# A change to a kernel

A Trainium2 kernel in raw Bass. Each change is traced through the code before it is run; then its result is given, and at the end why.

## The inputs

The reference program's inputs, by name, type and shape:

~~~text
x: float32 [384, 1024]
src: int32 [12288]
dst: int32 [12288]
edge_type_5: int32 [12288]
L0_gnn_edge_type_weights: float32 [4]
L0_gnn_wq: float32 [1024, 1024]
L0_gnn_bq: float32 [1024]
L0_gnn_wk: float32 [1024, 1024]
L0_gnn_bk: float32 [1024]
L0_gnn_wv: float32 [1024, 1024]
L0_gnn_bv: float32 [1024]
L0_gnn_wiq: float32 [1024, 1024]
L0_gnn_biq: float32 [1024]
L0_gnn_wik: float32 [1024, 1024]
L0_gnn_bik: float32 [1024]
L0_gnn_wiv: float32 [1024, 1024]
L0_gnn_biv: float32 [1024]
L0_gnn_wo: float32 [1024, 1024]
L0_gnn_bo: float32 [1024]
L0_mix_wq: float32 [1024, 1024]
L0_mix_wk: float32 [1024, 1024]
L0_mix_wv: float32 [1024, 1024]
L0_mix_wo: float32 [1024, 1024]
L0_mix_bo: float32 [1024]
L0_ffn_expert_sel: float32 [32, 1024]
L0_ffn_keys: float32 [32, 1024, 512]
L0_ffn_values: float32 [32, 512, 1024]
~~~

## The kernel

This version passes the check below. Parts that the changes do not touch are left out, as marked.

~~~python
from contextlib import ExitStack
import concourse.bass as bass
from concourse import mybir
F32 = mybir.dt.float32
FR = mybir.dt.float32r
BF16 = mybir.dt.bfloat16
F16 = mybir.dt.float16
I32 = mybir.dt.int32
U32 = mybir.dt.uint32
ACT = mybir.ActivationFunctionType
ALU = mybir.AluOpType
AX_X = mybir.AxisListType.X
P = 128
N = 384
NT = N // P
D = 1024
DC = D // P
H = 16
HD = D // H
E = 12288
EC = E // P
LAYERS = EC // 2
NE = 32
ES = 512
EF = ES // P
TOPK = 4
HALF = 512
SLOTS_MAX = (N * TOPK) // P + NE - 1
PAIRS_MIN, PAIRS_MAX = NE // 2, (SLOTS_MAX + 1) // 2
SLOTS = 2 * PAIRS_MAX + 1
FAR = 4096.0
NEG = -1.0e30
EPS_LN = 1e-5
EPS_MIX = 1e-6
RAW = 4
SUB = 4
RING = 5
XRAW = 8
XSUB = 8
XLEAD = 4
LEAD = 3
PROJ = [("mq", "F"), ("mk", "T"), ("mv", "T"), ("v", "F"), ("mo", "T"), ("q", "F"), ("v2", "T"),
        ("k", "F"), ("q2", "F"), ("k2", "F"), ("o", "T")]
CHUNKS = 4 * len(PROJ)
SUBS = 2 * CHUNKS
COLS = ["bq", "bk", "bv", "biq", "bik"]
CONSTS_AT = [("ident", P), ("after", P), ("ones", P), ("pair", P), ("iota", N), ("layer", EC), ("own", 2 * NT), ("first", NE)]
N_CONST = 6
N_ROWS = 3
def plan_jobs():
    names = ["xT0", "xT1", "mq0", "dup0", "mq1", "dup1", "mk0", "dup2", "mk1", "dup3", "mv0", "dup4",
             "mv1", "dup5", "lin", "edge0", "v0", "mix0", "edge1", "mix1", "v1", "mix2", "mT0", "mT1", "mo0", "mo1",
             "q0", "q1", "v20", "v21", "k0", "k1", "q20", "q21", "k20", "k21", "att", "o0", "o1"]
    proj = [n for n, _ in PROJ]
    kind = dict(PROJ)
    jobs, bank, signalled, sub, at = {}, 0, 0, 0, 0
    for n in names:
        base = n[:-1]
        if base in proj:
            banks = 4 if kind[base] == "F" else NT
        else:
            banks = {"edge": NT, "at": 0, "li": 3, "mix": 3}.get(base, 4)
        subs = 4 if base in proj else 0
        jobs[n] = dict(set=at % 2, first=bank, signals=signalled, banks=banks, sub=sub, sub_end=sub + subs, kind=kind.get(base), base=base,
                       half=int(n[-1]) if n[-1].isdigit() else 0)
        bank += banks
        signalled += banks - 1 if subs or base == "edge" else banks
        sub += subs
        at += 1
    order = list(jobs)
    for k, n in enumerate(order):
        prev = order[k - 2] if k >= 2 else None
        jobs[n]["free"] = jobs[prev]["first"] + jobs[prev]["banks"] if prev else 0
    return jobs, order
def gps_layer_kernel(nc, x, edges, etw, W, cols, rows, selT, keys, values, C, xt_dram, out):
    jobs, order = plan_jobs()
    assert jobs["o1"]["sub_end"] == SUBS
    ctx = ExitStack()
    with ctx:
        def sb(name, shape, dt):
            return ctx.enter_context(nc.sbuf_tensor(name, shape, dt))
        def sem(name):
            return ctx.enter_context(nc.semaphore(name))
        arena0 = (nc.sbuf_base + 31) // 32 * 32
        arena = sb("arena", [P, 3 * 6144 + 3 * 3072 + NT * DC], F32)
        def at(name, shape, dt, off):
            return nc.alloc_sbuf_tensor_at(name, shape, dt, offset=arena0 + off)
        KB = 1024
        A0, A1, A2, F0, F1, F2 = 0, 24 * KB, 48 * KB, 72 * KB, 84 * KB, 96 * KB
        xnh, xnl = at("xnh", [P, DC, N], FR, A0), at("xnl", [P, DC, N], FR, A0 + 12 * KB)
        mah, mal = at("mah", [P, DC, N], FR, A1), at("mal", [P, DC, N], FR, A1 + 12 * KB)
        mbh, mbl = at("mbh", [P, DC, N], FR, A2), at("mbl", [P, DC, N], FR, A2 + 12 * KB)
        xn = at("xn", [P, NT, D], F32, F0)
        mq = at("mq", [P, DC, N], F32, F0)
        q2 = at("q2", [P, DC, N], F32, F0)
        mk = at("mk", [P, NT, D], F32, F1)
        kvks = at("kvks", [P, DC, P + 2], F32, F1)
        k2 = at("k2", [P, DC, N], F32, F1)
        mv = at("mv", [P, NT, DC, P + 1], F32, F2)
        v2 = at("v2", [P, NT, D], F32, F2)
        bo_b = at("bo_b", [P, D], F32, A2)
        mbo_b = at("mbo_b", [P, D], F32, A2 + 4 * KB)
# ... lines 103 to 154 left out
        ident, after, ones = cst["ident"], cst["after"], cst["ones"]
# ... lines 156 to 162 left out
        w4 = sb("w4", [P, 5, 4], F32)
# ... lines 164 to 171 left out
        ps = [ctx.enter_context(nc.psum_tensor(f"ps{b}", [P, 512], F32)) for b in range(8)]
        s_x = [sem(f"s_x{t}") for t in range(NT)]
# ... lines 174 to 180 left out
        s_free = sem("s_free")
# ... lines 182 to 187 left out
        s_xn = sem("s_xn")
        s_spl = sem("s_spl")
# ... lines 190 to 197 left out
        s_pt = sem("s_pt")
        s_pv = sem("s_pv")
        s_oh_hi = sem("s_oh_hi")
        s_o = sem("s_o")
# ... lines 202 to 210 left out
        s_ra = sem("s_ra")
# ... lines 212 to 226 left out
        att_units = H * NT
        att_free = jobs["att"]["first"]
        elu_banks = []
        def attention_act(act):
            units = H * NT
            for t in range(units + 7):
                u = t - 1
                if 0 <= u < units:
                    act.wait_ge(s_sm, u + 1)
                    if u >= RING:
                        act.wait_ge(s_t, u - RING + 1)
                    nc.scalar.activation(pr[:, u % RING, :], sm[:, u % RING, :], ACT.Exp, bias=mx[:, 1, u:u + 1],
                                         accum_out=mx[:, 2, u:u + 1]).then_inc(s_e, 1)
                u = t - 4
                if 0 <= u < units:
                    h, n = u // NT, u % NT
                    act.wait_ge(s_t, u + 1)
                    if h >= 2:
                        act.wait_ge(s_pv, h - 1)
                    nc.scalar.activation(pT[:, h % 2, :, n * P:(n + 1) * P],
                                         ps[3 + u % 3][:, 0:N].rearrange("p (c n) -> p c n", n=P), ACT.Copy).then_inc(s_pt, 1)
                u = t - 6
                if u >= 0 and u % NT == NT - 1:
                    h = u // NT
                    r = slice(HD * (h % 2), HD * (h % 2) + HD)
                    act.wait_ge(s_pv, h + 1)
                    nc.scalar.activation(mbh[r, h // 2, :], ps[6 + h % 2][r, 0:N], ACT.Copy).then_inc(s_oh_hi, 1)
        def edge_mask(link, t, stage):
# ... lines 255 to 264 left out
            else:
                own_t = cst["own"][:, t:t + 1]
                link(nc.vector.tensor_scalar(mtmp[:, :], cst["iota"][:, :], own_t, None, ALU.is_equal))
                link(nc.vector.tensor_scalar(mtyp[:, :], mtmp[:, :], w4[:, 4, 3:4], None, ALU.mult))
                link(nc.vector.memset(mdef[:, :], NEG))
                link(nc.vector.copy_predicated(mdef[:, :], mtmp[:, :].bitcast(U32), mtyp[:, :]))
                link(nc.vector.copy_predicated(mdef[:, :], code_t.bitcast(U32), mval[:, :]))
                link(nc.vector.tensor_copy(code_t, mdef[:, :]))
        def attention_dve(dve):
            units = H * NT
            for t in range(units + 7):
                if t < units:
                    u = t
                    dve.wait_ge(s_s, u + 1)
                    if u >= RING:
                        dve.wait_ge(s_e, u - RING + 1)
                    nc.vector.tensor_tensor_reduce(out=sm[:, u % RING, :], in0=ps[u % 3][:, 0:N], in1=mask[:, u % NT, :], scale=1.0,
                                                   scalar=-3.0e38, op0=ALU.add, op1=ALU.max, accum_out=mx[:, 0, u:u + 1])\
                        .then_inc(s_free, 1)
                    dve.wait_ge(s_free, att_free + u + 1)
                    nc.vector.tensor_scalar(mx[:, 1, u:u + 1], mx[:, 0, u:u + 1], -1.0, None, ALU.mult).then_inc(s_sm, 1)
                u = t - 2
# ... lines 287 to 291 left out
                u = t - 6
                if u >= 0 and u % NT == NT - 1:
                    h = u // NT
                    r = slice(HD * (h % 2), HD * (h % 2) + HD)
                    dve.wait_ge(s_oh_hi, h + 1)
                    nc.vector.tensor_tensor(mbl[r, h // 2, :], ps[6 + h % 2][r, 0:N], mbh[r, h // 2, :].bitcast(F32), ALU.subtract)\
                        .then_inc(s_o, 1)
        def attention_pe(pe):
            units = H * NT
            pe.wait_ge(s_free, att_free)
            for t in range(units + 6):
                if t < units:
                    h, n = t // NT, t % NT
                    r = slice(HD * (h % 2), HD * (h % 2) + HD)
                    if t >= 3:
                        pe.wait_ge(s_free, att_free + t - 2)
                    nc.tensor.matmul(ps[t % 3][:, 0:N], q2[r, h // 2, n * P:(n + 1) * P], k2[r, h // 2, :],
                                     start=True, stop=True).then_inc(s_s, 1)
                u = t - 4
                if 0 <= u < units:
                    pe.wait_ge(s_p, u + 1)
                    if u >= 3:
                        pe.wait_ge(s_pt, u - 2)
                    for c in range(NT):
                        last = nc.tensor.transpose(ps[3 + u % 3][:, c * P:(c + 1) * P], pr[:, u % RING, c * P:(c + 1) * P], ident[:, :])
                    last.then_inc(s_t, 1)
                u = t - 5
                if u >= 0 and u % NT == NT - 1:
                    h = u // NT
                    pe.wait_ge(s_pt, u + 1)
                    if h >= 2:
                        pe.wait_ge(s_o, h - 1)
                    for c in range(NT):
                        last = nc.tensor.matmul(ps[6 + h % 2][:, 0:N], v2[:, c, (h // 2) * P:(h // 2 + 1) * P], pT[:, h % 2, c, :],
                                                start=(c == 0), stop=(c == NT - 1))
                    last.then_inc(s_pv, 1)
        block = ctx.enter_context(nc.Block())
        def bank_filled(eng, j, b):
            if b == j["banks"] - 1 and j["sub_end"] > j["sub"]:
                eng.wait_ge(s_used, j["sub_end"])
            elif b == j["banks"] - 1 and j["base"] == "edge":
                eng.wait_ge(s_ohu, (j["half"] + 1) * LAYERS)
            else:
                eng.wait_ge(s_bank, j["signals"] + b + 1)
        def load_done(c):
            return 16 * (c // RAW + 1)
        raw_of = [raw[:, r, :, :] for r in range(RAW)] + [t[:, :, :] for t in raw_x]
        wh_of = [wh[:, r, :, :] for r in range(SUB)] + [t[:, :, :] for t in wh_x]
        wl_of = [wl[:, r, :, :] for r in range(SUB)] + [t[:, :, :] for t in wl_x]
        def x_load_done(c, j):
            r = c % XRAW
            return 16 * ((CHUNKS // RAW if r < RAW else 0) + c // XRAW + 1) + 16 * j
        @block.sync
        def _(sp):
            for t in range(NT):
                sp.dma_start(acc[:, t, :], x[t * P:(t + 1) * P, :]).then_inc(s_x[t], 16)
            sp.wait_ge(s_const, 16 * N_CONST)
            for c in range(CHUNKS):
                if c >= RAW:
                    sp.wait_ge(s_lo, 2 * (c - RAW + 1))
                n = PROJ[c // 4][0]
                sp.dma_start(raw[:, c % RAW, :, :], W[n][c % 4]).then_inc(s_load[c % RAW], 16)
                if c == RAW - 1:
                    for to, n in ((bo_b, "bo"), (mbo_b, "mbo"), (biv_b, "biv")):
                        sp.dma_start(to[:, :], rows[n].to_broadcast([P, D])).then_inc(s_rows, 16)
            def expert_half(src_ap, e, half, c):
                sp.dma_start(raw_of[c % XRAW], src_ap[bass.ds(e, 1), half].rearrange("a p k n -> p (a k) n"))\
                    .then_inc(s_load[c % XRAW], 16)
            def expert_chunks(src_ap, e, c, j):
                for half in range(2):
                    sp.wait_ge(s_lo, SUBS + 2 * (c + half - XRAW + 1) + 16 * j)
                    expert_half(src_ap, e, half, c + half)
            for c, src_ap in enumerate((keys[0, 0], keys[0, 1], keys[1, 0], keys[1, 1], values[0, 0], values[0, 1], keys[2, 0], keys[2, 1])):
                if c < RAW:
# ... lines 366 to 371 left out
            def experts_of(j):
                return [sp.value_load(slotx[0:1, bass.ds(2 * j + q, 1)], min_val=0, max_val=NE - 1) for q in range(1, 5)]
            with sp.Fori(0, last - 1) as j:
                e = experts_of(j)
# ... lines 376 to 385 left out
        def _(pool):
            pool.wait_ge(s_rows, 16 * N_ROWS)
            pool.wait_ge(s_xn, NT)
            for t in range(NT):
                nc.gpsimd.tensor_tensor(acc[:, t, :], acc[:, t, :], bo_b[:, :], ALU.add).then_inc(s_pch, 1)
                pool.wait_ge(s_pch, t + 1)
            for t in range(NT):
                nc.gpsimd.tensor_tensor(acc[:, t, :], acc[:, t, :], mbo_b[:, :], ALU.add).then_inc(s_bias, 1)
            def pool_wait(s, value):
                pool.wait_ge(s, value)
                pool.sem_inc(s_seen, 1)
            def gather(s, p, count):
                nc.gpsimd.tensor_copy(gcol[p][:, :], gidx[:, bass.ds(s, 1)]).then_inc(s_pch, 1)
                pool_wait(s_pch, count)
                nc.gpsimd.indirect_dma_start(xg[p][:, :], None, xt_dram, bass.IndirectOffsetOnAxis(gcol[p][:, :].bitcast(U32), 0),
                                             bounds_check=N - 1, oob_is_err=False).then_inc(s_g[p], 16)
            def pool_slot(j, p, count, ahead):
# ... lines 403 to 410 left out
                nc.gpsimd.indirect_dma_start(out, bass.IndirectOffsetOnAxis(pcol[:, :].bitcast(U32), 0), ysb[p][:, :], None,
                                             bounds_check=N - 1, oob_is_err=False, compute_op=ALU.add).then_inc(s_sc, 16)
                pool_wait(s_sc, 16 * s + 16)
                pool.sem_inc(s_scd, 1)
# ... lines 415 to 433 left out
        def _(act):
            act.dma_start(ei[:, :, :], edges).then_inc(s_const, 16)
            act.dma_start(call[:, :], C["all"]).then_inc(s_const, 16)
            act.dma_start(w4[:, 0, :], etw.to_broadcast([P, 4])).then_inc(s_const, 16)
            act.dma_start(col[:, :, :], cols).then_inc(s_const, 16)
            act.dma_start(iotah[:, :], C["iotah"]).then_inc(s_const, 16)
# ... lines 440 to 442 left out
            def link(ins):
                chain[0] += 1
                ins.then_inc(s_ach, 1)
                act.wait_ge(s_ach, chain[0])
            def split(upto):
                for s in range(done[0], min(upto, SUBS)):
                    c = s // 2
                    act.wait_ge(s_load[c % RAW], load_done(c))
                    if s >= SUB:
                        act.wait_ge(s_used, s - SUB + 1)
                    nc.scalar.activation(wh[:, s % SUB], raw[:, c % RAW, 2 * (s % 2):2 * (s % 2) + 2, :], ACT.Copy)\
                        .then_inc(s_hi, 1)
                done[0] = max(done[0], min(upto, SUBS))
            def bank_of(j, b):
                return ps[4 * j["set"] + b]
            colno = {n: k for k, n in enumerate(COLS)}
            bias_of = {"v": "bv", "q": "bq", "k": "bk"}
            into = {"v": mah, "q": mbh, "k": mah}
            ahi = [0]
            act.wait_ge(s_spl, 1)
            link(nc.scalar.activation(w4[:, 2, :], w4[:, 1, :], ACT.Exp, scale=-1.0))
            nc.scalar.activation(w4[:, 3, :], w4[:, 2, :], ACT.Ln, bias=1.0).then_inc(s_ra, 1)
            split(2)
            for name in order:
                j = jobs[name]
                if name == "att":
                    attention_act(act)
                    continue
                split(j["sub_end"] + LEAD)
                oh_ = int(name[-1]) if name[-1].isdigit() else 0
                for b in range(j["banks"]):
                    pb = bank_of(j, b)
                    if b == 1:
                        split(j["sub_end"] + LEAD + 1)
                    base = j["base"]
                    if base in ("xT", "mT"):
                        bank_filled(act, j, b)
                        if name == "mT0" and b == 0:
                            act.wait_ge(s_bias, NT)
                        nc.scalar.activation((xnh if base == "xT" else mbh)[:, 4 * oh_ + b, :], pb[:, 0:N], ACT.Copy).then_inc(s_ahi, 1)
                    elif base in into:
                        bank_filled(act, j, b)
                        o = 4 * oh_ + b
                        nc.scalar.activation(into[base][:, o, :], pb[:, 0:N], ACT.Identity,
                                             bias=col[:, colno[bias_of[base]], o:o + 1]).then_inc(s_ahi, 1)
                    elif base in ("mq", "mk"):
                        width = N if base == "mq" else HALF
                        bank_filled(act, j, b)
                        if len(elu_banks) >= 2:
                            act.wait_ge(s_free, elu_banks[-2] + 1)
                        t = etmp[:, len(elu_banks) % 2, 0:width]
                        link(nc.scalar.activation(t, pb[:, 0:width], ACT.Relu, scale=-1.0))
                        nc.scalar.activation(t, t, ACT.Exp, scale=-1.0).then_inc(s_ahi, 1)
                        elu_banks.append(j["first"] + b)
            act.wait_ge(s_free, jobs["o1"]["first"] + jobs["o1"]["banks"] + att_units)
            for t in range(NT):
                act.dma_start(out[t * P:(t + 1) * P, :], acc[:, t, :]).then_inc(s_out, 16)
# ... lines 500 to 502 left out
            def split_expert(k, j):
                c = k // 2
                act.wait_ge(s_load[c % XRAW], x_load_done(c, j))
                if k >= XSUB or k < SUB:
                    act.wait_ge(s_used, SUBS + k + 1 - (XSUB if k >= XSUB else SUB) + 16 * j)
                nc.scalar.activation(wh_of[k % XSUB], raw_of[c % XRAW][:, 2 * (k % 2):2 * (k % 2) + 2, :], ACT.Copy)\
                    .then_inc(s_hi, 1)
# ... lines 510 to 514 left out
            act.wait_ge(s_r_t, 1)
            nc.scalar.activation(gates[:, :, :], ps[2][:, 0:NT * NE].rearrange("p (t e) -> p t e", e=NE), ACT.Exp,
                                 scale=-1.0).then_inc(s_ra, 1)
            def x_hi(count, p):
                act.wait_ge(s_xT, count)
                for b in range(2):
                    ins = nc.scalar.activation(xgTh[p][:, 4 * b:4 * b + 4, :], ps[2 + b][:, :].rearrange("p (c t) -> p c t", t=P), ACT.Copy)
                ins.then_inc(s_xhi, 1)
            def h_out(used, s):
                act.wait_ge(s_used, used)
                nc.scalar.activation(hsb[:, :], ps[0][:, :], ACT.Relu, scale=tabf[:, 1, bass.ds(s, 1)]).then_inc(s_h, 1)
            def h_hi(count, p):
                act.wait_ge(s_hT, count)
                nc.scalar.activation(hTh[p][:, :, :], ps[1][:, :].rearrange("p (c t) -> p c t", t=P), ACT.Copy).then_inc(s_hhi, 1)
            def y_second(j, p, used):
                act.wait_ge(s_used, used)
                act.wait_ge(s_scd, 2 * j + p + 1)
                nc.scalar.activation(ysb[p][:, HALF:D], ps[5 + 2 * p][:, :], ACT.Copy).then_inc(s_ye1, 1)
# ... lines 533 to 563 left out
        def _(dve):
            chain = [0]
            def link(ins):
                chain[0] += 1
                ins.then_inc(s_dch, 1)
                dve.wait_ge(s_dch, chain[0])
            done = [0]
            def split(upto):
                for s in range(done[0], min(upto, SUBS)):
                    dve.wait_ge(s_hi, s + 1)
                    nc.vector.tensor_tensor(wl[:, s % SUB], raw[:, (s // 2) % RAW, 2 * (s % 2):2 * (s % 2) + 2, :],
                                            wh[:, s % SUB].bitcast(F32), ALU.subtract).then_inc(s_lo, 1)
                done[0] = max(done[0], min(upto, SUBS))
            def row_stats(t, k):
                link(nc.vector.bn_stats(stats[:, t, k, :], acc[:, t, k * 512:(k + 1) * 512]))
            def norms(out_tile, done_sem):
                for t in range(NT):
                    link(nc.vector.bn_aggr(mv2[:, t, 0:2], stats[:, t, :, :].rearrange("p a b -> p (a b)")))
                v, y, z = mv2[:, :, 1], mv2[:, :, 2], mv2[:, :, 3]
                link(nc.vector.tensor_scalar(v, v, EPS_LN, None, ALU.add))
                link(nc.vector.tensor_single_scalar(z.bitcast(I32), v.bitcast(I32), 1, ALU.logical_shift_right))
                link(nc.vector.tensor_scalar(y.bitcast(I32), z.bitcast(I32), -1.0, float(0x5F3759DF), ALU.mult, ALU.add))
                for _ in range(3):
                    link(nc.vector.tensor_tensor(z, y, y, ALU.mult))
                    link(nc.vector.tensor_tensor(z, z, v, ALU.mult))
                    link(nc.vector.tensor_scalar(z, z, -0.5, 1.5, ALU.mult, ALU.add))
                    link(nc.vector.tensor_tensor(y, y, z, ALU.mult))
                for t in range(NT):
                    nc.vector.tensor_scalar(out_tile[:, t, :], acc[:, t, :], mv2[:, t, 0:1], mv2[:, t, 2:3],
                                            ALU.subtract, ALU.mult).then_inc(done_sem, 1)
            dve.wait_ge(s_const, 16 * N_CONST)
            link(nc.vector.tensor_copy(ef[:, 0:3, :], ei[:, :, :]))
            nc.vector.scalar_tensor_tensor(ef[:, 3, :], ef[:, 0, :], float(N), ef[:, 1, :], ALU.mult, ALU.add).then_inc(s_key, 1)
            dve.wait_ge(s_key, 1)
            link(nc.vector.tensor_scalar(ei[:, 2, :], ef[:, 2, :], 3.0, None, ALU.add))
            link(nc.vector.tensor_single_scalar(ei[:, 2, :], ei[:, 2, :], 3, ALU.bitwise_and))
            link(nc.vector.tensor_tensor(ei[:, 2, :], ei[:, 2, :], cst["layer"][:, :], ALU.add))
            link(nc.vector.tensor_single_scalar(code[:, :].bitcast(I32), ei[:, 2, :], 23, ALU.logical_shift_left))
            nc.vector.scalar_tensor_tensor(w4[:, 1, :], w4[:, 0, :], -1.0, w4[:, 0, :], ALU.mult, ALU.max).then_inc(s_spl, 1)
            for t in range(NT):
                dve.wait_ge(s_x[t], 16)
                for k in range(2):
                    row_stats(t, k)
            norms(xn, s_xn)
            link(nc.vector.memset(mv[:, :, :, P], 1.0))
            dve.wait_ge(s_ra, 1)
            link(nc.vector.scalar_tensor_tensor(w4[:, 4, :], w4[:, 0, :], 0.0, w4[:, 3, :], ALU.max, ALU.add))
            colno = {n: k for k, n in enumerate(COLS)}
            bias_of = {"v": "bv", "q": "bq", "k": "bk", "q2": "biq", "k2": "bik"}
            parts = {"v": (mah, mal), "q": (mbh, mbl), "k": (mah, mal)}
            ahi = 0
            elus = 0
            decode_at = ["mT1", "mo0", "mo1", "q0", "q1", "v20", "v21", "k0", "k1"]
            for name in order:
                j = jobs[name]
                if name == "att":
                    attention_dve(dve)
                    continue
                if not name.startswith("xT"):
                    split(j["sub_end"] + LEAD)
                half = int(name[-1]) if name[-1].isdigit() else 0
                base = j["base"]
                if name.startswith("edge"):
                    for c in range(LAYERS):
                        g = half * LAYERS + c
                        if g >= 4:
                            dve.wait_ge(s_ohu, g - 3)
                        nc.vector.tensor_scalar(ohs[:, g % 4, :], iotah[:, :], ef[:, 0, g:g + 1], None, ALU.is_equal)
                        nc.vector.tensor_scalar(ohd[:, g % 4, :], iotah[:, :], ef[:, 1, g:g + 1], ef[:, 2, g:g + 1],
                                                ALU.is_equal, ALU.mult).then_inc(s_oh, 1)
                for b in range(j["banks"]):
                    if b == 1:
                        split(half if name.startswith("xT") else j["sub_end"] + LEAD + 1)
                    pb = ps[4 * j["set"] + b]
                    if name != "lin":
                        bank_filled(dve, j, b)
                    if name.startswith("dup"):
                        for q in range(4):
                            g = 16 * half + 4 * b + q
                            last = nc.vector.scalar_tensor_tensor(junk[:, :], pb[:, q * P:(q + 1) * P], ef[:, 3, g:g + 1],
                                                                  after[:, :], ALU.is_equal, ALU.mult, accum_out=dup[:, g:g + 1])
                            if q < 3:
                                link(last)
                        last.then_inc(s_free, 1)
                        dve.wait_ge(s_free, j["first"] + b + 1)
                        if name == "dup5" and b == 3:
                            link(nc.vector.scalar_tensor_tensor(ef[:, 2, :], dup[:, :], 0.5, code[:, :], ALU.is_lt, ALU.mult))
                    elif base in ("xT", "mT"):
                        hi, lo = (xnh, xnl) if base == "xT" else (mbh, mbl)
                        ahi += 1
                        dve.wait_ge(s_ahi, ahi)
                        nc.vector.tensor_tensor(lo[:, 4 * half + b, :], pb[:, 0:N], hi[:, 4 * half + b, :].bitcast(F32),
                                                ALU.subtract).then_inc(s_free, 1)
                    elif base in parts:
                        hi, lo = parts[base]
                        o = 4 * half + b
                        ahi += 1
                        dve.wait_ge(s_ahi, ahi)
                        nc.vector.scalar_tensor_tensor(lo[:, o, :], pb[:, 0:N], col[:, colno[bias_of[base]], o:o + 1],
                                                       hi[:, o, :].bitcast(F32), ALU.add, ALU.subtract).then_inc(s_free, 1)
                    elif base in ("mq", "mk"):
                        width = N if base == "mq" else HALF
                        to = mq[:, 4 * half + b, :] if base == "mq" else mk[:, b, half * HALF:(half + 1) * HALF]
                        t = etmp[:, elus % 2, 0:width]
                        ahi += 1
                        dve.wait_ge(s_ahi, ahi)
                        elus += 1
                        nc.vector.scalar_tensor_tensor(to, pb[:, 0:width], 0.0, t, ALU.max, ALU.add).then_inc(s_free, 1)
                    elif base in ("q2", "k2"):
                        o = 4 * half + b
                        to = q2 if base == "q2" else k2
                        nc.vector.tensor_scalar(to[:, o, :], pb[:, 0:N], col[:, colno[bias_of[base]], o:o + 1],
                                                float(HD) ** -0.5 if base == "q2" else 1.0, ALU.add, ALU.mult).then_inc(s_free, 1)
                    elif base == "mv":
                        nc.vector.tensor_copy(mv[:, b, 4 * half:4 * half + 4, 0:P], pb[:, :].rearrange("p (c e) -> p c e", e=P)).then_inc(s_free, 1)
                    elif base == "v2":
                        if half == 0 and b == 0:
                            dve.wait_ge(s_rows, 16 * N_ROWS)
                        cs = slice(half * HALF, (half + 1) * HALF)
                        nc.vector.tensor_tensor(v2[:, b, cs], pb[:, :], biv_b[:, cs], ALU.add).then_inc(s_free, 1)
                    elif base in ("mo", "o"):
                        cs = slice(half * HALF, (half + 1) * HALF)
                        nc.vector.tensor_tensor(acc[:, b, cs], pb[:, :], acc[:, b, cs], ALU.add).then_inc(s_free, 1)
                    elif name.startswith("edge"):
                        if half == 0:
                            nc.vector.tensor_copy(mask[:, b, :], pb[:, 0:N]).then_inc(s_free, 1)
                        else:
                            nc.vector.tensor_copy(mtmp[:, :], pb[:, 0:N]).then_inc(s_free, 1)
                            dve.wait_ge(s_free, j["first"] + b + 1)
                            link(nc.vector.copy_predicated(mask[:, b, :], mtmp[:, :].bitcast(U32), mtmp[:, :]))
                    elif name == "lin":
                        if b == 0:
                            bank_filled(dve, j, 2)
# ... lines 697 to 700 left out
                        for k in range(2):
                            last = nc.vector.tensor_scalar(kvks[:, 3 * b:3 * b + n, P + k], view[:, :, P], cst["pair"][:, k * HD:k * HD + 1],
                                                           None, ALU.mult)
                        last.then_inc(s_free, 1)
                    elif base == "mix":
                        n = min(3, DC - 3 * b)
# ... lines 707 to 710 left out
                        last = nc.vector.tensor_tensor(mixed[:, half, 3 * b * P:(3 * b + n) * P].rearrange("p (c k e) -> p c k e", k=2, e=HD),
                                                       view[:, :, 0:P].rearrange("p c (k e) -> p c k e", k=2),
                                                       inv.rearrange("p (c k) -> p c k", k=2)[:, :, :, None].to_broadcast([P, n, 2, HD]), ALU.mult)
                        last.then_inc(s_free, 1)
                        dve.wait_ge(s_free, j["first"] + b + 1)
                if name in decode_at:
                    edge_mask(link, decode_at.index(name) // 3, decode_at.index(name) % 3)
                if name == "o0":
                    for t in range(NT):
                        dve.wait_ge(s_free, j["first"] + t + 1 + att_units)
                        row_stats(t, 0)
                if name == "o1":
                    dve.wait_ge(s_free, j["first"] + j["banks"] + att_units)
            def split_expert(k, j):
                dve.wait_ge(s_hi, SUBS + k + 1 + 16 * j)
                nc.vector.tensor_tensor(wl_of[k % XSUB], raw_of[(k // 2) % XRAW][:, 2 * (k % 2):2 * (k % 2) + 2, :],
                                        wh_of[k % XSUB].bitcast(F32), ALU.subtract).then_inc(s_lo, 1)
# ... lines 728 to 736 left out
            def step(ins):
                rv[0] += 1
                ins.then_inc(s_rv, 1)
            def steps_done():
                dve.wait_ge(s_rv, rv[0])
            def rlink(ins):
                step(ins)
                steps_done()
# ... lines 745 to 747 left out
            rlink(nc.vector.memset(small[:, 2, :], 0.0))
            dve.wait_ge(s_ra, 2)
            rlink(nc.vector.tensor_scalar(gates[:, :, :], gates[:, :, :], 1.0, None, ALU.add))
            rlink(nc.vector.reciprocal(gates[:, :, :], gates[:, :, :]))
# ... lines 752 to 773 left out
            rlink(nc.vector.tensor_tensor(small[:, 5, :], small[:, 4, :], cst["first"][:, :], ALU.subtract))
            rlink(nc.vector.tensor_tensor(rank[:, :, :], ranks, cst["first"][:, None, :].to_broadcast([P, NT, NE]), ALU.add))
# ... lines 776 to 804 left out
            rlink(nc.vector.tensor_tensor(cmp[:, :, :], small[:, 3, None, :].to_broadcast([P, SLOTS - NE, NE]),
                                          iota[:, 0:SLOTS - NE, None].to_broadcast([P, SLOTS - NE, NE]), ALU.is_le))
            rlink(nc.vector.tensor_reduce(tabf[:, 0, NE:SLOTS], cmp[:, :, :], AX_X, ALU.add))
            rlink(nc.vector.tensor_scalar(slotx[:, NE:SLOTS], tabf[:, 0, NE:SLOTS], float(NE - 1), None, ALU.min))
            rlink(nc.vector.tensor_copy(slotx[:, 0:NE], iota[:, 0:NE]))
            rlink(nc.vector.tensor_scalar(slots[:, :], small[:, 3, NE - 1:NE], float(NE - 1), None, ALU.add))
            nc.vector.tensor_single_scalar(slots[:, :], slots[:, :], 1, ALU.logical_shift_right).then_inc(s_slots, 1)
            dve.wait_ge(s_slots, 1)
            dve.wait_ge(s_r, 3)
            tab = ps[2][:, 0:2 * SLOTS].rearrange("p (m s) -> p m s", s=SLOTS)
            step(nc.vector.tensor_scalar(gidx[:, :], tab[:, 0, :], -1.0, FAR, ALU.mult, ALU.add))
            step(nc.vector.tensor_copy(tabf[:, 1, :], tab[:, 1, :]))
            steps_done()
            dve.sem_inc(s_tab, 1)
            def x_lo(count, p):
                dve.wait_ge(s_xhi, count)
                for b in range(2):
                    ins = nc.vector.tensor_tensor(xgTl[p][:, 4 * b:4 * b + 4, :], ps[2 + b][:, :].rearrange("p (c t) -> p c t", t=P),
                                                  xgTh[p][:, 4 * b:4 * b + 4, :].bitcast(F32), ALU.subtract)
                ins.then_inc(s_xlo, 1)
            def h_lo(count, p):
                dve.wait_ge(s_hhi, count)
                nc.vector.tensor_tensor(hTl[p][:, :, :], ps[1][:, :].rearrange("p (c t) -> p c t", t=P),
                                        hTh[p][:, :, :].bitcast(F32), ALU.subtract).then_inc(s_hlo, 1)
            def y_first(j, p, used):
                dve.wait_ge(s_used, used)
                dve.wait_ge(s_scd, 2 * j + p + 1)
                nc.vector.tensor_copy(ysb[p][:, 0:HALF], ps[4 + 2 * p][:, :]).then_inc(s_ye0, 1)
            def dve_slot(j, p, ahead):
                k = 8 * p
                for q in range(8, 11):
                    split_expert(k + q, j)
                if ahead:
                    x_lo(2 * j + p + 3, p)
                split_expert(k + 11, j)
                y_first(j, p, SUBS + 10 + 8 * p + 16 * j)
                h_lo(2 * j + p + 2, 1 - p)
                for q in range(12, 16):
                    split_expert(k + q, j)
# ... lines 844 to 846 left out
            x_lo(1, 0)
            x_lo(2, 1)
            for k in range(4, 4 + XLEAD):
                split_expert(k, 0)
            h_lo(1, 0)
            with dve.Fori(0, last) as j:
                for p in range(2):
                    dve_slot(j, p, True)
            dve_slot(last, 0, False)
            y_first(last, 1, SUBS + 14 + 16 * last)
        @block.tensor
        def _(pe):
            def mm3(o, ah, al, bh_, bl_, start, stop):
                nc.tensor.matmul(o, ah, bh_, start=start, stop=False)
                nc.tensor.matmul(o, ah, bl_, start=False, stop=False)
                return nc.tensor.matmul(o, al, bh_, start=False, stop=stop)
            src_of = {"mq": (xnh, xnl), "mk": (xnh, xnl), "mv": (xnh, xnl), "v": (xnh, xnl), "q": (xnh, xnl), "k": (xnh, xnl),
                      "mo": (mbh, mbl), "v2": (mah, mal), "q2": (mbh, mbl), "k2": (mah, mal), "o": (mbh, mbl)}
            needs = {"mo": "mT1", "v2": "v1", "q2": "q1", "k2": "k1", "mq": "xT1"}
            end = {n: jobs[n]["first"] + jobs[n]["banks"] for n in order}
            pe.wait_ge(s_const, 16 * N_CONST)
            for name in order:
                j = jobs[name]
                if name == "att":
                    attention_pe(pe)
                    continue
                half = int(name[-1]) if name[-1].isdigit() else 0
                base = j["base"]
                shift = att_units if name in ("o0", "o1") else 0
                if j["free"]:
                    pe.wait_ge(s_free, j["free"] + shift)
                if base in needs and half == 0:
                    pe.wait_ge(s_free, end[needs[base]])
                if name == "o0":
                    pe.wait_ge(s_o, H)
                bk = [ps[4 * j["set"] + b] for b in range(4)]
                if name.startswith("dup"):
                    pe.wait_ge(s_key, 1)
                    for b in range(4):
                        for q in range(4):
                            g = 16 * half + 4 * b + q
                            last = nc.tensor.transpose(bk[b][:, q * P:(q + 1) * P], ef[:, 3, g:g + 1].to_broadcast([P, P]), ident[:, :])
                        last.then_inc(s_bank, 1)
                elif base in ("xT", "mT"):
                    if base == "mT":
                        pe.wait_ge(s_free, end["mix2"])
                    for t in range(NT):
                        if base == "xT":
                            pe.wait_ge(s_xn, t + 1)
                        for b in range(4):
                            o = 4 * half + b
                            last = nc.tensor.transpose(bk[b][:, t * P:(t + 1) * P], (xn if base == "xT" else mixed)[:, t, o * P:(o + 1) * P],
                                                       ident[:, :])
                            if t == NT - 1:
                                last.then_inc(s_bank, 1)
                elif name.startswith("edge"):
                    for c in range(LAYERS):
                        g = half * LAYERS + c
                        pe.wait_ge(s_oh, g + 1)
                        for t in range(NT):
                            last = nc.tensor.matmul(bk[t][:, 0:N], ohs[:, g % 4, t * P:(t + 1) * P], ohd[:, g % 4, :],
                                                    start=(c == 0), stop=(c == LAYERS - 1))
                            if c == LAYERS - 1 and t < NT - 1:
                                last.then_inc(s_bank, 1)
                        last.then_inc(s_ohu, 1)
                elif name == "lin":
                    pe.wait_ge(s_free, end["mv1"])
                    for c in range(DC):
                        for t in range(NT):
                            last = nc.tensor.matmul(bk[c // 3][:, (c % 3) * (P + 1):(c % 3 + 1) * (P + 1)], mk[:, t, c * P:(c + 1) * P],
                                                    mv[:, t, c, :], start=(t == 0), stop=(t == NT - 1))
                        if c % 3 == 2 or c == DC - 1:
                            last.then_inc(s_bank, 1)
                elif base == "mix":
                    if half == 0:
                        pe.wait_ge(s_free, end["lin"])
                    for c in range(DC):
                        last = nc.tensor.matmul(bk[c // 3][:, (c % 3) * (P + 2):(c % 3 + 1) * (P + 2)], mq[:, c, half * P:(half + 1) * P],
                                                kvks[:, c, :], start=True, stop=True)
                        if c % 3 == 2 or c == DC - 1:
                            last.then_inc(s_bank, 1)
                else:
                    xh, xl = src_of[base]
                    for q in range(4):
                        s = j["sub"] + q
                        pe.wait_ge(s_lo, s + 1)
                        for kb in range(2):
                            i = 2 * q + kb
                            first, fin = q == 0 and kb == 0, q == 3 and kb == 1
                            for b in range(j["banks"]):
                                if j["kind"] == "F":
                                    bs = slice(b * P, (b + 1) * P)
                                    last = mm3(bk[b][:, 0:N], wh[:, s % SUB, kb, bs], wl[:, s % SUB, kb, bs],
                                               xh[:, i, :], xl[:, i, :], first, fin)
                                else:
                                    bs = slice(b * P, (b + 1) * P)
                                    last = mm3(bk[b][:, :], xh[:, i, bs], xl[:, i, bs],
                                               wh[:, s % SUB, kb, :], wl[:, s % SUB, kb, :], first, fin)
                                if fin and b < j["banks"] - 1:
                                    last.then_inc(s_bank, 1)
                        last.then_inc(s_used, 1)
            for t in range(NT):
                pe.wait_ge(s_xt, t + 1)
                for b in range(DC):
                    if t == 0 and b == 4:
                        pe.wait_ge(s_free, end["o1"] + att_units)
                    last = nc.tensor.transpose(ps[b][:, t * P:(t + 1) * P], xt[:, t, b * P:(b + 1) * P], ident[:, :])
                    if t == NT - 1:
# ... lines 955 to 976 left out
            last.then_inc(s_r, 1)
            def half_chunk(k, j, lhs, q, o, first, fin):
                pe.wait_ge(s_lo, SUBS + k + 1 + 16 * j)
                for kb in range(2):
                    b = 2 * q + kb
                    last = mm3(o, lhs[0][:, b, :], lhs[1][:, b, :], wh_of[k % XSUB][:, kb, :], wl_of[k % XSUB][:, kb, :],
                               first and kb == 0, fin and kb == 1)
                last.then_inc(s_used, 1)
            def do_keys(k, j, p, count, quarters=range(4)):
                pe.wait_ge(s_xlo, count)
                for q in quarters:
                    half_chunk(k + q, j, (xgTh[p], xgTl[p]), q, ps[0][:, :], q == 0, q == 3)
            def do_values(k, j, p, v):
                if v == 0:
                    pe.wait_ge(s_hlo, 2 * j + p + 1)
                pe.wait_ge((s_ye0, s_ye1)[v], 2 * j + p + 1)
                for q in range(2):
                    half_chunk(k + q, j, (hTh[p], hTl[p]), q, ps[4 + 2 * p + v][:, :], q == 0, q == 1)
            def x_T(p, landed):
                pe.wait_ge(s_g[p], landed)
                for b in range(DC):
                    last = nc.tensor.transpose(ps[2 + b // 4][:, (b % 4) * P:(b % 4 + 1) * P], xg[p][:, b * P:(b + 1) * P], ident[:, :])
                last.then_inc(s_xT, 1)
            def h_T(count):
                pe.wait_ge(s_h, count)
                for b in range(EF):
                    last = nc.tensor.transpose(ps[1][:, b * P:(b + 1) * P], hsb[:, b * P:(b + 1) * P], ident[:, :])
                last.then_inc(s_hT, 1)
            def pe_slot(j, p, ahead):
                do_keys(4 + 8 * p, j, 1 - p, 2 * j + p + 2)
                if ahead:
                    x_T(p, 16 * j + 32)
                do_values(8 + 8 * p, j, p, 0)
                h_T(2 * j + p + 2)
                do_values(10 + 8 * p, j, p, 1)
# ... lines 1012 to 1024 left out
def kernel(**inputs):
# ... lines 1026 to 1031 left out
    def given(name, a):
        a = _np.ascontiguousarray(a)
        arrays["in_" + name] = a
        return nc.dram_tensor("in_" + name, a.shape, _mybir.dt.from_np(a.dtype), kind="ExternalInput").ap()
    a = {k: _np.asarray(v) for k, v in inputs.items()}
    def edge_layout(v):
        return v.reshape(EC, P).T
    def weight_layout(w):
        return w.T.reshape(2, 4, P, 2, HALF).transpose(3, 0, 2, 1, 4).reshape(4, P, 4, HALF)
# ... lines 1041 to 1043 left out
    W = {n: given("w_" + n, weight_layout(a[names[n]])) for n, _ in PROJ}
# ... lines 1045 to 1052 left out
    consts = {
        "ident": _np.eye(P), "after": p[None, :] > p[:, None], "ones": _np.ones((P, P)),
        "pair": (p[None, :] // HD) == (p[:, None] // HD), "iota": _np.tile(_np.arange(N), (P, 1)),
        "layer": _np.tile(4 * (_np.arange(EC) % LAYERS) + 32, (P, 1)), "own": _np.concatenate([tok, FAR - tok], axis=1),
        "first": _np.tile(P * _np.arange(NE), (P, 1)),
    }
    C = {"all": given("c_all", _np.concatenate([_np.asarray(consts[n]).astype(f4) for n, _ in CONSTS_AT], axis=1))}
    C["iotah"] = given("c_iotah", consts["iota"].astype(_np.float16))
    xt_dram = nc.dram_tensor("xt_dram", (N, D), F32).ap()
    out = nc.dram_tensor("out_dram", (N, D), F32, kind="ExternalOutput").ap()
# ... lines 1063 to 1068 left out
~~~

## The check

Each version is built for the chip and then run in the instruction-level simulator with its race detector on. The run must end, and the outputs must be finite and agree with the reference within bounds. A version can fail by a data race, a semaphore race, a deadlock, NaN or inf, wrong values, a read of memory that it has not written, or a refusal by the build. The simulator fills memory that was never written with NaN and refuses most reads of bytes that still belong to an earlier tile.

## Change 1, to the kernel above

~~~diff
--- before.py
+++ after.py
@@ -49,7 +49,7 @@
 N_ROWS = 3
 def plan_jobs():
     names = ["xT0", "xT1", "mq0", "dup0", "mq1", "dup1", "mk0", "dup2", "mk1", "dup3", "mv0", "dup4",
-             "mv1", "dup5", "lin", "edge0", "v0", "mix0", "edge1", "mix1", "v1", "mix2", "mT0", "mT1", "mo0", "mo1",
+             "mv1", "dup5", "lin", "edge0", "v0", "mix0", "edge1", "mix1", "mix2", "v1", "mT0", "mT1", "mo0", "mo1",
              "q0", "q1", "v20", "v21", "k0", "k1", "q20", "q21", "k20", "k21", "att", "o0", "o1"]
     proj = [n for n, _ in PROJ]
     kind = dict(PROJ)
@@ -333,6 +333,9 @@
                 eng.wait_ge(s_ohu, (j["half"] + 1) * LAYERS)
             else:
                 eng.wait_ge(s_bank, j["signals"] + b + 1)
+        def split_early(name):
+            k = order.index(name)
+            return k + 1 == len(order) or jobs[order[k + 1]]["kind"] is not None
         def load_done(c):
             return 16 * (c // RAW + 1)
         raw_of = [raw[:, r, :, :] for r in range(RAW)] + [t[:, :, :] for t in raw_x]
@@ -459,20 +462,21 @@
             bias_of = {"v": "bv", "q": "bq", "k": "bk"}
             into = {"v": mah, "q": mbh, "k": mah}
             ahi = [0]
-            act.wait_ge(s_spl, 1)
-            link(nc.scalar.activation(w4[:, 2, :], w4[:, 1, :], ACT.Exp, scale=-1.0))
-            nc.scalar.activation(w4[:, 3, :], w4[:, 2, :], ACT.Ln, bias=1.0).then_inc(s_ra, 1)
             split(2)
             for name in order:
                 j = jobs[name]
                 if name == "att":
                     attention_act(act)
                     continue
+                if name == "dup0":
+                    act.wait_ge(s_spl, 1)
+                    link(nc.scalar.activation(w4[:, 2, :], w4[:, 1, :], ACT.Exp, scale=-1.0))
+                    nc.scalar.activation(w4[:, 3, :], w4[:, 2, :], ACT.Ln, bias=1.0).then_inc(s_ra, 1)
                 split(j["sub_end"] + LEAD)
                 oh_ = int(name[-1]) if name[-1].isdigit() else 0
                 for b in range(j["banks"]):
                     pb = bank_of(j, b)
-                    if b == 1:
+                    if b == 1 and split_early(name):
                         split(j["sub_end"] + LEAD + 1)
                     base = j["base"]
                     if base in ("xT", "mT"):
@@ -591,6 +595,11 @@
                 for t in range(NT):
                     nc.vector.tensor_scalar(out_tile[:, t, :], acc[:, t, :], mv2[:, t, 0:1], mv2[:, t, 2:3],
                                             ALU.subtract, ALU.mult).then_inc(done_sem, 1)
+            for t in range(NT):
+                dve.wait_ge(s_x[t], 16)
+                for k in range(2):
+                    row_stats(t, k)
+            norms(xn, s_xn)
             dve.wait_ge(s_const, 16 * N_CONST)
             link(nc.vector.tensor_copy(ef[:, 0:3, :], ei[:, :, :]))
             nc.vector.scalar_tensor_tensor(ef[:, 3, :], ef[:, 0, :], float(N), ef[:, 1, :], ALU.mult, ALU.add).then_inc(s_key, 1)
@@ -600,14 +609,7 @@
             link(nc.vector.tensor_tensor(ei[:, 2, :], ei[:, 2, :], cst["layer"][:, :], ALU.add))
             link(nc.vector.tensor_single_scalar(code[:, :].bitcast(I32), ei[:, 2, :], 23, ALU.logical_shift_left))
             nc.vector.scalar_tensor_tensor(w4[:, 1, :], w4[:, 0, :], -1.0, w4[:, 0, :], ALU.mult, ALU.max).then_inc(s_spl, 1)
-            for t in range(NT):
-                dve.wait_ge(s_x[t], 16)
-                for k in range(2):
-                    row_stats(t, k)
-            norms(xn, s_xn)
             link(nc.vector.memset(mv[:, :, :, P], 1.0))
-            dve.wait_ge(s_ra, 1)
-            link(nc.vector.scalar_tensor_tensor(w4[:, 4, :], w4[:, 0, :], 0.0, w4[:, 3, :], ALU.max, ALU.add))
             colno = {n: k for k, n in enumerate(COLS)}
             bias_of = {"v": "bv", "q": "bq", "k": "bk", "q2": "biq", "k2": "bik"}
             parts = {"v": (mah, mal), "q": (mbh, mbl), "k": (mah, mal)}
@@ -623,6 +625,9 @@
                     split(j["sub_end"] + LEAD)
                 half = int(name[-1]) if name[-1].isdigit() else 0
                 base = j["base"]
+                if name == "mq1":
+                    dve.wait_ge(s_ra, 1)
+                    link(nc.vector.scalar_tensor_tensor(w4[:, 4, :], w4[:, 0, :], 0.0, w4[:, 3, :], ALU.max, ALU.add))
                 if name.startswith("edge"):
                     for c in range(LAYERS):
                         g = half * LAYERS + c
@@ -632,7 +637,7 @@
                         nc.vector.tensor_scalar(ohd[:, g % 4, :], iotah[:, :], ef[:, 1, g:g + 1], ef[:, 2, g:g + 1],
                                                 ALU.is_equal, ALU.mult).then_inc(s_oh, 1)
                 for b in range(j["banks"]):
-                    if b == 1:
+                    if b == 1 and (name.startswith("xT") or split_early(name)):
                         split(half if name.startswith("xT") else j["sub_end"] + LEAD + 1)
                     pb = ps[4 * j["set"] + b]
                     if name != "lin":
@@ -862,7 +867,7 @@
                 return nc.tensor.matmul(o, al, bh_, start=False, stop=stop)
             src_of = {"mq": (xnh, xnl), "mk": (xnh, xnl), "mv": (xnh, xnl), "v": (xnh, xnl), "q": (xnh, xnl), "k": (xnh, xnl),
                       "mo": (mbh, mbl), "v2": (mah, mal), "q2": (mbh, mbl), "k2": (mah, mal), "o": (mbh, mbl)}
-            needs = {"mo": "mT1", "v2": "v1", "q2": "q1", "k2": "k1", "mq": "xT1"}
+            needs = {"mo": "mT", "v2": "v", "q2": "q", "k2": "k", "mq": "xT"}
             end = {n: jobs[n]["first"] + jobs[n]["banks"] for n in order}
             pe.wait_ge(s_const, 16 * N_CONST)
             for name in order:
@@ -875,10 +880,9 @@
                 shift = att_units if name in ("o0", "o1") else 0
                 if j["free"]:
                     pe.wait_ge(s_free, j["free"] + shift)
-                if base in needs and half == 0:
-                    pe.wait_ge(s_free, end[needs[base]])
                 if name == "o0":
-                    pe.wait_ge(s_o, H)
+                    pe.wait_ge(s_pt, att_units)
+                    pe.wait_ge(s_o, H - 1)
                 bk = [ps[4 * j["set"] + b] for b in range(4)]
                 if name.startswith("dup"):
                     pe.wait_ge(s_key, 1)
@@ -929,6 +933,11 @@
                     xh, xl = src_of[base]
                     for q in range(4):
                         s = j["sub"] + q
+                        if base in needs and half == 0:
+                            made_by = jobs[needs[base] + str(q // 2)]
+                            pe.wait_ge(s_free, made_by["first"] + 2 * (q % 2) + 2)
+                        if name == "o0":
+                            pe.wait_ge(s_o, 4 * (q + 1))
                         pe.wait_ge(s_lo, s + 1)
                         for kb in range(2):
                             i = 2 * q + kb
~~~

### Trace

1. The hunks in order.
   - `names`: `mix2` and `v1` swap, so bank sets, `first`, `signals`, `sub` and `free` are recomputed.
   - New helper `split_early`.
   - ACT: the Exp/Ln on `w4` moves from the top to `dup0`. The b==1 split becomes conditional.
   - DVE: row stats and `norms` move before the `s_const` wait. The `w4[:, 4]` op moves to `mq1`. The b==1 split becomes conditional.
   - PE: `needs` holds bases, and the wait goes per quarter q. `o0` waits `s_pt` 48 and `s_o` 15, then `s_o` 4(q+1).

2. Swap and banks. Positions: edge1 18 (set 0), mix1 19 (set 1), mix2 20 (set 0), v1 21 (set 1), mT0 22 (set 0), mT1 23 (set 1). `free` is the end of `order[k-2]`: mix2 waits for edge1, v1 for mix1, mT0 for mix2, mT1 for v1. Each predecessor has the same set. All three engines walk `order`, so `signals` and `first` match the new sequence. `sub` depends only on projection jobs, and their mutual order is unchanged: v0 is 24..28, v1 is 28..32.

3. Swap and SBUF. v1 reads `xnh/xnl` and writes `mah/mal`; mix2 reads `mq` and `kvks` and writes `mixed`. The placement of `mixed` is left out. mix0 and mix1 already wrote it between v0 and v1, and q and k read `xnh` afterwards, so an overlap with those would show in the earlier order too. mT waits `end["mix2"]`, which is now simply earlier. Later v2 needs v1's end, handled in step 7.

4. DVE start. Do the stats or `norms` need a constant? They read `acc`, guarded by `s_x[t]` 16, and use immediates. `xn` goes to PE through `s_xn`. The pool engine changes `acc` only after `s_xn` reaches 3, when all reads of `acc` are over. `ei`, `ef`, `code` and `w4[:, 1]` are still written after `s_const`, and `s_key` precedes dup0 on DVE. No constant is read early.

5. ACT `w4`. At dup0 ACT waits `s_spl` 1, which DVE increments before its job loop, so no cycle arises. `link` holds Exp before Ln; `chain` is a running count on ACT, and mq0's links merely take the earlier numbers. DVE waits `s_ra` 1 at mq1; ACT reaches dup0 before mq1. Its reader, `edge_mask`, first runs after mT1. The second `s_ra` increment remains the gates one. Did the removed first `s_spl` wait also guard `col` for ACT? The first use of `col` is v0, after dup0's wait, and DVE had passed `s_const` before incrementing. Covered.

6. Conditional splits. xT0: next is xT1, kind None, so ACT does split(3) only. xT1: next is mq0, so split(4), subs 0..3, with no `s_used` wait. DVE keeps split(1) at xT1's bank 1 and needs `s_hi` 1, supplied by split(2). mq0 skips its early split; dup0 does split(7), then at b==1 split(8), where s=7 waits `s_used` 4, met when mq0 is done. mq1 starts with split(11), s=10 waits `s_used` 7, which PE reaches using subs 4..6, all ready. Middle: mix0 split(31) waits `s_used` 27, inside v0; mix2 at b==1 split(32) waits 28, v0 done; v1 consumes 28..31. Last: k21 (sub_end 80) gives split(83), no early one; after att, o0 does split(87), s=83 waiting for 80 and s=86 for 83. DVE follows through `s_hi`. Can DVE block inside the split while PE needs its `s_free`? At job start DVE needs at most the first three subs of that job, whose `s_free` waits refer to earlier DVE jobs. Early splits need only the current job's last sub. No cycle forms.

7. Quarter waits. Sub q reads i=2q, 2q+1. For mq: q=0 waits xT0 first+2 (banks 0, 1 = o 0, 1), q=1 first+4 (o 2, 3), q=2 xT1 first+2 (o 4, 5), q=3 first+4 (o 6, 7). DVE's `s_free` increment for a bank comes after `s_ahi`, so hi and lo are both written. `s_free` is incremented by DVE only, and the Trainium skill describes its queue as strict FIFO. For mo, v2, q2 and k2 the keys "mT0", "v0", "q0", "k0" and their "1" forms exist. Half 1 follows half 0 on PE.

8. Does starting mq0 early overwrite `xn` at F0 while xT1's transposes read it? DVE writes `mq` only after mq0's bank signal, raised on the last quarter; PE matmuls complete in program order per the Trainium skill, so all the transposes are over. The same argument protects `mbh` under q (after mo) and `mah` under k (after v2): those writes wait for their own job's banks. Does DVE finish xT1's banks before PE needs them? Set 1 is next reused by dup0, which waits `free`=8.

9. o0. Index 37, set 1, three banks: ps4, ps5, ps6. Attention used ps3..5 for transposes, read by ACT with `s_pt`; waiting 48 covers all of them. ps6 holds even heads, the last being 14; its DVE read raises `s_o` to 15, and that read waited for ACT's `s_oh_hi`. Head 15 is in ps7, which o0 does not touch, so no bank conflict. `s_free` k21's end + 48 covers the score reads in ps0..2.

10. o0's operands. Sub q reads chunks 2q and 2q+1, heads 4q..4q+3, so `s_o` 4, 8, 12, 16. The last head's rows 64..127 of chunk 7 are read at q=3 under `s_o` 16. `s_o` comes only from DVE attention, which needs nothing from o0. DVE lines 287 to 291 are left out; they presumably scale `pr` and raise `s_p`, and the change does not alter them. o1 in set 0 waits att first + 48, as its banks ps0..2 require.

11. Weighing. Nothing found fails. The riskiest new access is o0's matmul writing ps6 while head 15 is still being drained; `pe.wait_ge(s_o, H - 1)` with head 15 in ps7 closes it, and `pe.wait_ge(s_o, 4 * (q + 1))` closes its operand. The residual doubt is unseen placement of `mixed` and the unseen expert prefetch waits. The forecast is a pass.

Verdict before the run: it passes the check (chance of passing: 90 in 100).

### Result

The version passed the check.

## Why change 1 passed

A near version failed with a data race:

~~~text
PsumBankConflict: PSUM bank conflict (core 0): PE WRITE(ps6) and the earlier DVE READ(ps6) both use PSUM bank 6, partitions 0-31, and nothing orders them: the earlier instruction is DVE instruction #844 and engine PE is only synchronized with DVE instructions through #843.
Prior Instruction I-3299 : DVE TensorTensor wait:S[s_oh_hi]>=15 out=[dt.float32r@mbl_54_set+2688:[[3072, 64], [1, 384]]] in=[dt.float32@ps6_set:[[512, 64], [1, 384]], dt.float32@mbh_53_set+2688:[[3072, 64], [1, 384]]] op=AluOpType.subtract  update:S[s_o]++1
[cut]
~~~

From that version to this one:

~~~diff
--- before.py
+++ after.py
@@ -881,4 +881,7 @@
                 if j["free"]:
                     pe.wait_ge(s_free, j["free"] + shift)
+                if name == "o0":
+                    pe.wait_ge(s_pt, att_units)
+                    pe.wait_ge(s_o, H - 1)
                 bk = [ps[4 * j["set"] + b] for b in range(4)]
                 if name.startswith("dup"):
~~~

The tightest place is the start of `o0`. Its first matmuls write ps4, ps5 and ps6 (set 1, three banks) without the old wait for all 16 heads. In attention, `ps[6 + h % 2]` puts even heads in ps6, so head 14 is the last there. Its DVE subtract raises `s_o` to 15.

`pe.wait_ge(s_o, H - 1)` waits for exactly that increment. The subtract had itself waited for ACT's read through `s_oh_hi`. Head 15 uses ps7, outside `o0`'s banks, and `pe.wait_ge(s_o, 4 * (q + 1))` holds back each operand chunk.

The near version lacked the two waits before the matmuls. Its quarter 0 asked only for `s_o` 4, and `attention_pe` had waited at most for 14. The message names the missed read: the subtract with `S[s_oh_hi]>=15`, writing mbl at 2688 = 7 × 384, which is chunk 7, head 14. PE knew DVE only through #843, likely the last softmax step.

The added `s_pt` 48 wait adds nothing: the last head's `pe.wait_ge(s_pt, u + 1)` already reaches 48.

The deciding rule comes from the message, and the Trainium skill's PSUM page agrees: two engines on one bank and quadrant must be ordered.

On a chip. No chip run of this version is shown, and a pass in the simulator leaves that open.

The trace in hindsight. The forecast was right. Step 9 decided it: ps6's last reader is head 14, covered by `s_o` 15, and the near version's message confirms that this exact read needs the wait. Its credit to the new `s_pt` 48 wait is harmless, since `attention_pe` had already waited for 48. Step 6 places two splits one job late: `mq0` and `v0` already run split(7) and split(31) at their own start, so the same calls at `dup0` and `mix0` find nothing left to do and wait for nothing. The semaphore values it gives are right, and its conclusion stands. Step 3 rested partly on the left-out placement of `mixed`, and step 10 on left-out DVE lines ("presumably scale"). The pass settles both doubts for the simulator, along with the one about the unseen expert prefetch waits.

To carry over. When one wait for all attention heads is split into per-quarter operand waits, check the output banks separately: find the last reader of each PSUM bank that the first matmul overwrites, and the semaphore value that this reader raises.
